# Re-placement of the early-expert buffers in the second-phase SBUF overlay, with added waits in the early GELU stage

A Trainium2 kernel in raw Bass, reviewed for correctness before it was run.

## The reference

~~~python
import numpy as np
import jax
import jax.numpy as jnp
def _softmax(x, axis=-1):
    return jax.nn.softmax(x, axis=axis)
def _gelu(x):
    return jax.nn.gelu(x, approximate=True)
def _silu(x):
    return jax.nn.silu(x)
def _sigmoid(x):
    return jax.nn.sigmoid(x)
def _layernorm(x, axis=-1, eps=1e-05):
    m = jnp.mean(x, axis=axis, keepdims=True)
    v = jnp.var(x, axis=axis, keepdims=True)
    return (x - m) / jnp.sqrt(v + eps)
def _scatter_add(tgt, idx, src, axis=0):
    return tgt.at[idx].add(src)
def _segment_sum(src, seg, n):
    return jax.ops.segment_sum(src, seg, n)
kernel_name = 'mk_adaln_d1_jaxref_r4_f00bca'
def setup_inputs(seed: int=0):
    np.random.seed(seed)
    _w = jnp.asarray
    def _L0_attn_setup():
        import jax, jax.numpy as jnp
        import numpy as np
        EPS = 1e-08
        def _combine(c1, c2):
            a1, b1 = c1
            a2, b2 = c2
            return (a1 * a2, a2 * b1 + b2)
        key = jax.random.key(seed)
        ks = jax.random.split(key, 5)
        B, S, D = (4, 512, 256)
        H = 2 * D
        x = jax.random.normal(ks[0], (B, S, D), dtype=jnp.float32)
        rms_scale = jnp.ones((D,), dtype=jnp.float32)
        split_scale = jax.random.uniform(ks[1], (D,), dtype=jnp.float32)
        W_K = jax.random.normal(ks[2], (D, H), dtype=jnp.float32) * D ** (-0.5)
        W_ugg = jax.random.normal(ks[3], (D, 3 * H), dtype=jnp.float32) * D ** (-0.5)
        W_out = jax.random.normal(ks[4], (H, D), dtype=jnp.float32) * H ** (-0.5)
        return {'x': x, 'rms_scale': rms_scale, 'split_scale': split_scale, 'W_K': W_K, 'W_ugg': W_ugg, 'W_out': W_out}
    _L0_attn_in = _L0_attn_setup()
    def _L0_ffn_setup():
        import jax, jax.numpy as jnp
        import numpy as np
        N_EMBED = 256
        FFN_HIDDEN = 1024
        NUM_EXPERTS = 8
        TOP_K = 2
        key = jax.random.key(seed)
        ks = jax.random.split(key, 8)
        d, f, E = (N_EMBED, FFN_HIDDEN, NUM_EXPERTS)
        s_d = 1.0 / np.sqrt(d)
        s_f = 1.0 / np.sqrt(f)
        return {'x': jax.random.normal(ks[0], (2, 512, d), dtype=jnp.float32), 'Wg': jax.random.uniform(ks[1], (d, E), jnp.float32, -s_d, s_d), 'bg': jax.random.uniform(ks[2], (E,), jnp.float32, -s_d, s_d), 'W1': jax.random.uniform(ks[3], (E, d, f), jnp.float32, -s_d, s_d), 'b1': jax.random.uniform(ks[4], (E, f), jnp.float32, -s_d, s_d), 'W2': jax.random.uniform(ks[5], (E, f, d), jnp.float32, -s_f, s_f), 'b2': jax.random.uniform(ks[6], (E, d), jnp.float32, -s_f, s_f)}
    _L0_ffn_in = _L0_ffn_setup()
    _L0_c = _w((lambda *s: np.random.randn(*s).astype(np.float32) * 0.05)(4, 256))
    _L0_wmod = _w((lambda *s: np.random.randn(*s).astype(np.float32) * 0.05)(256, 6 * 256) * 256 ** (-0.5))
    _d = {'L0_attn_x': _L0_attn_in['x'], 'L0_attn_rms_scale': _L0_attn_in['rms_scale'], 'L0_attn_split_scale': _L0_attn_in['split_scale'], 'L0_attn_W_K': _L0_attn_in['W_K'], 'L0_attn_W_ugg': _L0_attn_in['W_ugg'], 'L0_attn_W_out': _L0_attn_in['W_out'], 'L0_ffn_Wg': _L0_ffn_in['Wg'], 'L0_ffn_bg': _L0_ffn_in['bg'], 'L0_ffn_W1': _L0_ffn_in['W1'], 'L0_ffn_b1': _L0_ffn_in['b1'], 'L0_ffn_W2': _L0_ffn_in['W2'], 'L0_ffn_b2': _L0_ffn_in['b2'], 'L0_c': _L0_c, 'L0_wmod': _L0_wmod}
    _x0 = _d['L0_attn_x']
    _d['L0_attn_x'] = jax.random.normal(jax.random.fold_in(jax.random.key(seed), 1), (4, 1024, 256), dtype=_x0.dtype)
    del _x0
    return _d
def reference(L0_attn_x, L0_attn_rms_scale, L0_attn_split_scale, L0_attn_W_K, L0_attn_W_ugg, L0_attn_W_out, L0_ffn_Wg, L0_ffn_bg, L0_ffn_W1, L0_ffn_b1, L0_ffn_W2, L0_ffn_b2, L0_c, L0_wmod):
    def _L0_attn_ref(x, rms_scale, split_scale, W_K, W_ugg, W_out):
        import jax, jax.numpy as jnp
        import numpy as np
        EPS = 1e-08
        def _combine(c1, c2):
            a1, b1 = c1
            a2, b2 = c2
            return (a1 * a2, a2 * b1 + b2)
        B, S, D = x.shape
        residual = x
        norm = jnp.linalg.norm(x, axis=-1, keepdims=True) * D ** (-0.5)
        xn = rms_scale * x / (norm + EPS) * split_scale
        K = jax.nn.sigmoid(xn @ W_K)
        u, g_in, g_out = jnp.split(xn @ W_ugg, 3, axis=-1)
        u = u * jax.nn.sigmoid(g_in) * (1.0 - K)
        g_out = jax.nn.sigmoid(g_out)
        Kshift = jnp.concatenate([jnp.zeros_like(K[:, :1]), K[:, :-1]], axis=1)
        _, outputs = jax.lax.associative_scan(_combine, (Kshift, u), axis=1)
        y = outputs * g_out @ W_out
        return y + residual
    def _L0_ffn_ref(x, Wg, bg, W1, b1, W2, b2):
        import jax, jax.numpy as jnp
        import numpy as np
        N_EMBED = 256
        FFN_HIDDEN = 1024
        NUM_EXPERTS = 8
        TOP_K = 2
        gate_scores = jax.nn.softmax(x @ Wg + bg, axis=-1)
        topk_scores, topk_idx = jax.lax.top_k(gate_scores, TOP_K)
        topk_scores = topk_scores / (jnp.sum(topk_scores, axis=-1, keepdims=True) + 1e-08)
        onehot = jax.nn.one_hot(topk_idx, NUM_EXPERTS, dtype=x.dtype)
        combine_w = jnp.einsum('bsk,bske->bse', topk_scores, onehot)
        output = jnp.zeros_like(x)
        for e in range(NUM_EXPERTS):
            h = jax.nn.gelu(x @ W1[e] + b1[e])
            y = h @ W2[e] + b2[e]
            output = output + y * combine_w[..., e:e + 1]
        return output
    x = L0_attn_x
    mod = (_silu(L0_c) @ L0_wmod).reshape(L0_c.shape[0], 6, 1, -1)
    sa, ca, ga, sb, cb, gb = (mod[:, 0], mod[:, 1], mod[:, 2], mod[:, 3], mod[:, 4], mod[:, 5])
    ga = (2 * (ga >= 0) - 1) * jnp.maximum(jnp.abs(ga), 0.25)
    gb = (2 * (gb >= 0) - 1) * jnp.maximum(jnp.abs(gb), 0.25)
    h = _layernorm(x, axis=-1) * (1 + ca) + sa
    x = x + ga * _L0_attn_ref(h, L0_attn_rms_scale, L0_attn_split_scale, L0_attn_W_K, L0_attn_W_ugg, L0_attn_W_out)
    h = _layernorm(x, axis=-1) * (1 + cb) + sb
    x = x + gb * _L0_ffn_ref(h, L0_ffn_Wg, L0_ffn_bg, L0_ffn_W1, L0_ffn_b1, L0_ffn_W2, L0_ffn_b2)
    return x
_drawn_inputs = setup_inputs
def setup_inputs(seed=0):
    import zlib
    import numpy as np
    out = dict(_drawn_inputs(seed))
    spreads = {'L0_attn_rms_scale': (1.0, 0.6)}
    factors = {'L0_attn_split_scale': 4.433,
     'L0_attn_W_K': 8.0,
     'L0_ffn_bg': 8.0,
     'L0_ffn_b1': 25.42,
     'L0_ffn_b2': 8.0}
    for name, (base, spread) in spreads.items():
        noise = np.random.default_rng([zlib.crc32(name.encode()), seed]).standard_normal(out[name].shape)
        drawn = base * np.exp(spread * noise) if base else spread * noise
        out[name] = jnp.asarray(drawn.astype(out[name].dtype))
    for name, factor in factors.items():
        out[name] = (out[name] * factor).astype(out[name].dtype)
    return out
~~~

## The kernel before

This version failed with a data race:

~~~text
RaceCondition: Single-core race (core 0)
READ(hb) without proper synchronization with prior op WRITE(gbrE) that updates s_early_gb to 32, but this READ only waited on s_early_gb >= 0. The prior op is SDMA packets on SWDGE queue 0 (qPoolDynamic) engines 0,1,2,3,4,5,6,7,8,9,10,11,12,13,14,15 (#51 on engine 0).
Prior Instruction I-1355 :  PL DMACopy out=[dt.float32@gbrE_set+256:[[1024, 128], [1, 256]]] in=[dt.float32@mod_rows_set:[[256, 24], [1, 256]], dt.int32@xmE_set+13:[[32, 128], [1, 1]], R[Pool_last_index_1353]] queue=qPoolDynamic mode=Copy oob_is_err=True cce_op=AluOpType.bypass single_packet=False ant_dge_precooked=False  update:S[s_early_gb]+=16
Current Instruction I-11649 : DVE TensorTensor wait:S[s_x2_scaled]>=6 out=[dt.float32@x2b_set+1024:[[2048, 128], [1, 512]]] in=[dt.float32@hb_set+3072:[[4096, 128], [1, 512]], dt.float32@yb0_set:[[512, 128], [1, 512]]] op=AluOpType.subtract 
~~~

Parts that the change does not touch are left out, as marked.

~~~python
from contextlib import ExitStack
import concourse.bass as bass
from concourse import mybir
F32 = mybir.dt.float32
F32R = mybir.dt.float32r
BF16 = mybir.dt.bfloat16
I32 = mybir.dt.int32
ALU = mybir.AluOpType
ACT = mybir.ActivationFunctionType
AX = mybir.AxisListType.X
D = 256
H = 512
E = 8
FF = 1024
NF = FF // 128
T = 512
TE = 256
EARLY = 512
EARLY_GROUPS = 5
MW = 8
DW = D + MW
NG = 8
NB = 4
TOK = NG * T
CAP = TOK
MAGIC = 0x5F3759DF
KINDS = (("k_ready", 0), ("in_gated", 2), ("scanned", 1), ("o_gated", 3))
X_LOADED = ("x_loaded0", "x_loaded1", "x_loaded2")
SEMAPHORES = (
    "x_loaded0", "x_loaded1", "x_loaded2", "wk_loaded", "wugg_loaded", "wout_loaded", "wmod_loaded", "wmod2_loaded",
    "vec_loaded", "gate_loaded", "b2_loaded", "const_made", "iota_made", "vec_turned", "vec_copied", "c_sigmoid",
    "c_silu", "scale_made", "mod_made", "mod0_copied", "mod_copied", "mod_guarded", "mod_written", "mod_loaded0",
    "mod_loaded1", "mod_loaded2", "zero_made", "pads_zeroed", "w_high", "w_low", "wout_gated", "b1_copied",
    "x_stats", "x_scaled", "h_ready", "h_squared", "rms_ready", "xn_ready", "xn_turned", "xn_high", "xn_low",
    "hx_ready", "main_done", "in_gated", "k_ready", "out_gated", "u_gated", "w_ready", "scanned",
    "o_gated", "projected", "x2_ready", "x2_stored0", "x2_stored1",
    "x2_stats", "x2_scaled", "x2_scaled_last", "h2_ready", "h2_ready_last", "h2_turned", "h2t_copied", "logits_done",
    "chosen", "ranked", "ranks_read", "places_ready", "sent0", "sent1", "sent2", "counted", "early_counted", "early_known", "early_loaded",
    "early_turned", "early_rows", "early_hidden", "early_gelu", "early_summed", "early_meta", "early_gb", "early_taken",
    "early_ready", "early_sent", "total_counted", "counts_ready", "gate_diff", "gate_sigmoid", "weights_ready", "pad_places", "pads_sent0",
    "pads_sent1", "few_ready", "pads_done", "meta_made", "meta_copied", "gb_loaded", "tick_pool", "tick_sp",
    "raw_loaded0", "raw_loaded1", "split_high1", "split_high2", "split_low1", "split_low2", "rows_loaded",
    "rows_turned", "rows_high", "rows_low", "layer1_done", "gelu_done", "hidden_low", "layer2_done", "y_taken",
    "y_ready", "y_sent0", "y_sent1", "dve_a", "dve_b", "dve_c", "act_own", "pool_own",
)
def build(nc, x, rms, split, W_K, W_ugg, W_out, Wg, bg, W1, b1, W2, b2, c, wmod, out):
    x_rows = x.rearrange("b s d -> (b s) d")
    out_rows = out.rearrange("b s d -> (b s) d")
    Xd = nc.dram_tensor("disp_x", (E * CAP + E * 256, DW), F32, kind="Internal").ap()
    Xm = Xd.rearrange("r (q c) -> (r q) c", c=MW)
    modd = nc.dram_tensor("mod_rows", (NB, 6 * D), F32, kind="Internal").ap()
    def rows(t, g):
        return t[g * T:(g + 1) * T, :].rearrange("(j p) d -> p j d", p=128)
    with ExitStack() as ctx:
        def sb(stack, name, shape, dt=F32):
            return stack.enter_context(nc.sbuf_tensor(name, shape, dt))
        h2all = sb(ctx, "h2all", [128, 4 * NG, DW])
        wraw0 = sb(ctx, "wraw", [128, 4096])
        mb = sb(ctx, "mb", [128, 3, 6 * D])
        x2b = sb(ctx, "x2b", [128, 2, 4, D])
        ident = sb(ctx, "ident", [128, 128])
        upper = sb(ctx, "upper", [128, 128], BF16)
        ones = sb(ctx, "ones", [128, 128], BF16)
        zcol = sb(ctx, "zcol", [128, 1])
        vrow = sb(ctx, "vrow", [76, 128])
        vT = sb(ctx, "vT", [128, 76])
        sv = sb(ctx, "sv", [128, 2])
        sgc = sb(ctx, "sgc", [128, 8])
        scT = sb(ctx, "scT", [128, 2, NB])
        wg = sb(ctx, "wg", [128, 2, E])
        bgb = sb(ctx, "bgb", [128, E])
        ioi = sb(ctx, "ioi", [128, 210], I32)
        iof = sb(ctx, "iof", [128, 210])
        bst = sb(ctx, "bst", [128, 2, 4, 6])
        mv = sb(ctx, "mv", [128, 2, 4, 2])
        nt = sb(ctx, "nt", [128, 8, 4])
        rsn = sb(ctx, "rsn", [128, 2, 2, 4])
        ss = sb(ctx, "ss", [128, 2, 4])
        rin = sb(ctx, "rin", [128, 2, 4])
        rsn2 = sb(ctx, "rsn2", [128, 2, 2, 4])
        Lg = sb(ctx, "Lg", [128, 4, E])
        mx1 = sb(ctx, "mx1", [128, 4])
        mx2 = sb(ctx, "mx2", [128, 4])
        rt = sb(ctx, "rt", [128, 4, 4, E])
        rmin = sb(ctx, "rmin", [128, 4])
        sel = sb(ctx, "sel", [128, 2, 4, E])
        selb = sb(ctx, "selb", [128, 4, E], BF16)
        csum = sb(ctx, "csum", [128, E], BF16)
        pos = sb(ctx, "pos", [128, 2, 4 * NG], I32)
        exw = sb(ctx, "exw", [128, 4, E + 1])
        sgw = sb(ctx, "sgw", [128, 4, E + 1])
        wsum = sb(ctx, "wsum", [128, 2, 4])
        prem = sb(ctx, "prem", [128, 2, MW])
        prex = sb(ctx, "prex", [128, 4, 2, E])
        prei = sb(ctx, "prei", [128, 2, E], I32)
        nf = sb(ctx, "nf", [128, 2, E])
        few = sb(ctx, "few", [128, 1], I32)
        gl = sb(ctx, "gl", [128, 1])
        skip = sb(ctx, "skip", [128, 1])
        skipi = sb(ctx, "skipi", [128, 2], I32)
        ncmp = sb(ctx, "ncmp", [128, 2, E, 14])
        kf2 = sb(ctx, "kf2", [128, 2, E])
        kpk = sb(ctx, "kpk", [128, 2], I32)
        kf = sb(ctx, "kf", [128, E])
        nmint = sb(ctx, "nmint", [128, E], I32)
        tp = [ctx.enter_context(nc.psum_tensor(f"tp{i}", [128, 512], F32)) for i in range(2)]
        mm = [ctx.enter_context(nc.psum_tensor(f"mm{i}", [128, 512], F32)) for i in range(4)]
        yb = [ctx.enter_context(nc.psum_tensor(f"yb{i}", [128, 512], F32)) for i in range(2)]
        with ExitStack() as p1:
            WH = sb(p1, "WH", [128, 2, 2048], F32R)
            WL = sb(p1, "WL", [128, 2, 2048], F32R)
            kb = sb(p1, "kb", [128, 4, T + 1])
            sgi = sb(p1, "sgi", [128, 2, T])
            ob = sb(p1, "ob", [128, T])
            og = sb(p1, "og", [128, 2, T])
            wog = sb(p1, "wog", [128, 2, 4, D])
            cy = sb(p1, "cy", [128, 4])
            wo = sb(p1, "wo", [128, 4, D])
            xnb = sb(p1, "xnb", [128, 4, D])
            xb = sb(p1, "xb", [128, 3, 4, D])
            hb = sb(p1, "hb", [128, 4, 4, D])
            sqj = sb(p1, "sqj", [128, 4, D])
            h2T = sb(p1, "h2T", [128, 2, T])
            xh = sb(p1, "xh", [128, 2, 2, T], F32R)
            xl = sb(p1, "xl", [128, 2, 2, T], F32R)
        with ExitStack() as p2:
            SH = [None, None]
            SL = [None, None]
            for i in range(2):
                SH[i] = sb(p2, f"SH{i}", [128, 4096], F32R)
                SL[i] = sb(p2, f"SL{i}", [128, 4096], F32R)
            xinE = sb(p2, "xinE", [128, 4, DW])
            fE = sb(p2, "fE", [128, 2, EARLY])
            hE = sb(p2, "hE", [128, NF, EARLY])
            gbrE = sb(p2, "gbrE", [128, 4, D])
            xin = sb(p2, "xin", [128, 2, DW])
            xm = sb(p2, "xm", [128, 2, MW])
            tokb = sb(p2, "tokb", [128, 2], I32)
            wsl = sb(p2, "wsl", [128, 3, 2, 2])
            wB = sb(p2, "wB", [128, 2])
            nom = sb(p2, "nom", [128, 2])
            gbr = sb(p2, "gbr", [128, 2, D])
            fh = sb(p2, "fh", [128, 2, TE], F32R)
            fl = sb(p2, "fl", [128, 2, TE], F32R)
            h32 = sb(p2, "h32", [128, 2, TE])
            hh = sb(p2, "hh", [128, NF, TE], F32R)
            hl = sb(p2, "hl", [128, NF, TE], F32R)
            ysb = sb(p2, "ysb", [128, 2, D])
            ytmp = sb(p2, "ytmp", [128, 2, D])
            tokn = sb(p2, "tokn", [128, 2], I32)
            b1T = sb(p2, "b1T", [128, E * NF])
            xmE = sb(p2, "xmE", [128, 4, MW])
            tokE = sb(p2, "tokE", [128, 4], I32)
            wslE = sb(p2, "wslE", [128, 3, 4, 2])
            wE = sb(p2, "wE", [128, 4])
        x2f = x2b[:, :, :, :].rearrange("p a j d -> p (a j d)")
        b2b = x2f.rearrange("p (e d) -> p e d", e=E)
        modr = x2f[0:NB, 0:6 * D]
        mtmp = x2f[0:NB, 6 * D:8 * D].rearrange("p (a d) -> p a d", a=2)
        h2f = h2all[:, :, :].rearrange("p a d -> p (a d)")
        wmod_sb = h2f[:, 0:12 * D].rearrange("p (c n) -> p c n", c=2)
        zfill = h2all[:, 31, :]
        wraw = [wraw0[:, :], h2f[:, 0:4096]]
        ysbE = fE[:, :, :].rearrange("p k (a d) -> p (k a) d", a=2)
        w1raw = wraw0[:, 0:2048].rearrange("p (c n) -> p c n", c=2)
        w2raw = wraw0[:, 2048:4096].rearrange("p (c n) -> p c n", c=NF)
        wat = wraw[0].rearrange("p (c n) -> p c n", c=2)
        em8 = iof[:, 0:32].rearrange("p (j e) -> p j e", j=4)
        ebase = iof[:, 32:64].rearrange("p (j e) -> p j e", j=4)
        thr = iof[:, 64:176].rearrange("p (e m) -> p e m", e=E)
        tq = iof[:, 176:178]
        nom0 = iof[:, 178:180]
        nomE = iof[:, 204:208]
        p32 = iof[:, 196:204].rearrange("p (h i) -> p h i", h=2)
        dump = iof[:, 180:196].rearrange("p (j e) -> p j e", j=2)
        S = {name: ctx.enter_context(nc.semaphore("s_" + name)) for name in SEMAPHORES}
        own = {"dve_a": 0, "dve_b": 0, "dve_c": 0, "act_own": 0, "pool_own": 0}
        def past(e, name, n):
            if n > 0:
                e.wait_ge(S[name], n)
        def bc(ap, j):
            return ap.unsqueeze(1).to_broadcast([128, j, ap.shape[-1]])
        def link(e, ins, name):
            own[name] += 1
            ins.then_inc(S[name], 1)
            e.wait_ge(S[name], own[name])
        def lk(e, ins, name):
            own[name] += 1
            n = own[name]
            ins.then_inc(S[name], 1)
            yield
            e.wait_ge(S[name], n)
        def weave(*chains):
            live = list(chains)
            while live:
                for chain in list(live):
                    if next(chain, "done") == "done":
                        live.remove(chain)
        def mod(b, n):
            return mb[:, b % 3, n * D:(n + 1) * D]
        def kinds_of(part):
            return slice(0, H) if part == 0 else slice(H, 4 * H)
        def at_logits(g):
            return tp[0][:, 0:4 * E] if g < NG - 2 else mm[2][:, 0:4 * E]
        def sent_by(g):
            return "sent0" if g < 4 else "sent1" if g < EARLY_GROUPS else "sent2"
        def at_places(g):
            return tp[0][:, 128:160] if g < NG - 2 else mm[3][:, 0:4 * E]
        def split_high(e, n, q):
            r = slice(q * 512, (q + 1) * 512)
            if q in (0, 4):
                e.wait_ge(S[f"raw_loaded{n % 2}"], 32 * (n // 2 + 1))
            done = S["split_high1" if q < 4 else "split_high2"]
            if q < 4 and n:
                e.tensor_copy(SH[n % 2][:, r], wraw[n % 2][:, r]).then_inc(done, 1)
            else:
                e.activation(SH[n % 2][:, r], wraw[n % 2][:, r], ACT.Copy).then_inc(done, 1)
        def split_low(e, n, q):
            r = slice(q * 512, (q + 1) * 512)
            e.wait_ge(S["split_high1" if q < 4 else "split_high2"], 4 * n + q % 4 + 1)
            e.tensor_tensor(SL[n % 2][:, r], wraw[n % 2][:, r], SH[n % 2][:, r].bitcast(F32), ALU.subtract)\
                .then_inc(S["split_low1" if q < 5 else "split_low2"], 1)
        def split_done(e, n):
            e.wait_ge(S["split_low1"], 5 * (n + 1))
            e.wait_ge(S["split_low2"], 3 * (n + 1))
        def counts_of(e):
            rs = [e.alloc_register(f"counts{h}") for h in range(2)]
            for h in range(2):
                e.reg_load(rs[h], kpk[0:1, h:h + 1])
            return rs
        def count_of(e, rs, n):
            k, half = (e.alloc_register(f"{name}{n}") for name in ("tiles", "half"))
            e.reg_alu(half, rs[n // (E // 2)], 5 * (n % (E // 2)), ALU.logical_shift_right)
            e.reg_alu(k, half, 1, ALU.logical_shift_right)
            e.reg_alu(k, k, 15, ALU.bitwise_and)
            e.reg_alu(half, half, 1, ALU.bitwise_and)
            return e.snap(k, min_val=1, max_val=CAP // TE - 1), half
        def more_tiles(e, rs, n, tile):
            k, half = count_of(e, rs, n)
            with e.Fori(0, k):
                tile(False, 2)
            with e.If_ne(half, 0):
                tile(False, 1)
        def tiles(e, rs, n, tile):
            tile(True, 2)
            more_tiles(e, rs, n, tile)
        def counter(e, engine, names):
            rl = {k: e.alloc_register(f"{engine}_{k}") for k in names}
            for r in rl.values():
                e.reg_mov(r, 0)
# ... lines 251 to 260 left out
        def sp_program(e):
# ... lines 262 to 265 left out
            def load_w2(n):
                raw = wraw[n % 2]
                e.dma_start(raw[:, 2048:4096].rearrange("p (c n) -> p c n", c=NF),
                            W2[n].rearrange("(c p) n -> p c n", p=128)).then_inc(S[f"raw_loaded{n % 2}"], 16)
            e.dma_start(xb[:, 0, :, :], rows(x_rows, 0)).then_inc(S["x_loaded0"], 16)
# ... lines 271 to 298 left out
            def store_x2(g):
                e.wait_ge(S["x2_ready"], g + 1)
                e.dma_start(rows(out_rows, g), x2b[:, g % 2, :, :]).then_inc(S[f"x2_stored{g % 2}"], 16)
            for g in range(NG):
# ... lines 303 to 346 left out
            for n in range(E):
# ... lines 348 to 359 left out
                def tile(first, parts):
                    load(rows_of)
                    if first and n + 2 < E:
                        split_done(e, n)
                        if n == 0:
                            e.wait_ge(S["early_summed"], NF)
                        load_w1(n + 2)
                if n == 0:
# ... lines 368 to 376 left out
        def pool_program(e):
# ... lines 378 to 486 left out
            for j in range(4):
                e.indirect_dma_start(out=gbrE[:, j, :], out_offset=None, in_=modd.rearrange("b (n d) -> (b n) d", d=D),
                                     in_offset=bass.IndirectOffsetOnAxis(ap=xmE[:, j, 5:6].bitcast(I32), axis=0))\
                    .then_inc(S["early_gb"], 16)
# ... lines 491 to 502 left out
                    e.indirect_dma_start(out=gbr[:, j, :], out_offset=None, in_=modd.rearrange("b (n d) -> (b n) d", d=D),
                                         in_offset=bass.IndirectOffsetOnAxis(ap=xm[:, j, 5:6].bitcast(I32), axis=0))\
                        .then_inc(S["gb_loaded"], 16)
            def add(j):
                e.indirect_dma_start(out=out_rows, out_offset=bass.IndirectOffsetOnAxis(ap=tokb[:, j:j + 1], axis=0),
                                     in_=ysb[:, j, :], in_offset=None, compute_op=ALU.add)\
                    .then_inc(S["y_sent1" if j else "y_sent0"], 16)
            e.wait_ge(S["x2_stored0"], 16 * (NG // 2))
            e.wait_ge(S["x2_stored1"], 16 * (NG // 2))
            e.reg_mov(rl["meta_copied"], 1)
            gather()
            e.wait_ge(S["pad_places"], 2)
            e.wait_ge(S["few_ready"], 1)
            r_few = e.alloc_register("pool_few")
            e.reg_load(r_few, few[0:1, 0:1])
            with e.If_ne(r_few, 0):
                for n in range(1, E):
                    pads_put(e, n)
                e.wait_ge(S["pads_sent1"], 32 * (E - 1))
            e.sem_inc(S["pads_done"], 1)
            for j in range(4):
                e.wait_ge(S["early_ready"], j + 1)
                past(e, "early_sent", 16 * j)
                e.indirect_dma_start(out=out_rows, out_offset=bass.IndirectOffsetOnAxis(ap=tokE[:, j:j + 1], axis=0),
                                     in_=ysbE[:, j, :], in_offset=None, compute_op=ALU.add).then_inc(S["early_sent"], 16)
            e.wait_ge(S["early_sent"], 64)
            for n in range(E):
                def tile(first, parts):
                    if first and n + 1 < E:
                        for q in range(5, 8):
                            split_low(e, n + 1, q)
                    due("y_ready", 1)
                    if not (first and n == 0):
                        due("y_sent0", 0)
                        due("y_sent1", 0)
                    add(0)
                    if parts == 2:
                        due("y_ready", 1)
                    gather()
                    if parts == 2:
                        due("y_sent0", 16)
                        add(1)
                        e.reg_add(rl["y_sent1"], rl["y_sent1"], 16)
                    else:
                        e.reg_add(rl["y_sent0"], rl["y_sent0"], 16)
                tiles(e, ks, n, tile)
            due("gb_loaded", 32)
            due("y_sent0", 0)
            due("y_sent1", 0)
        def act_program(e):
            def weights_high(part, k):
                cols = kinds_of(part)
                e.wait_ge(S[("wk_loaded", "wugg_loaded")[part]], 16)
                e.wait_ge(S["scale_made"], 1)
                e.activation(WH[:, k, cols], wat[:, k, cols], ACT.Copy, scale=sv[:, k:k + 1]).then_inc(S["w_high"], 1)
            def mod_rows(n):
                e.wait_ge(S["mod_made"], n + 3)
                e.activation(modr[:, n * 512:(n + 1) * 512], mm[n][0:NB, :], ACT.Copy).then_inc(S["mod_copied"], 1)
            def ln1_scale(g):
                e.wait_ge(S["x_stats"], g + 1)
                past(e, "x2_ready", g - 3)
                for j in range(4):
                    i = e.activation(hb[:, g % 4, j, :], xb[:, g % 3, j, :], ACT.Identity,
                                     scale=rsn[:, g % 2, 0, j:j + 1], bias=rsn[:, g % 2, 1, j:j + 1])
                i.then_inc(S["x_scaled"], 1)
            def ln1_square(g):
                e.wait_ge(S["h_ready"], g + 1)
                past(e, "rms_ready", g - 1)
                past(e, "h_squared", g)
                for j in range(4):
                    i = e.activation(sqj[:, j, :], hb[:, g % 4, j, :], ACT.Square, accum_out=ss[:, g % 2, j:j + 1])
                i.then_inc(S["h_squared"], 1)
            def ln1_xn(g):
                e.wait_ge(S["rms_ready"], g + 1)
                past(e, "xn_turned", 2 * g)
                for j in range(4):
                    i = e.activation(xnb[:, j, :], hb[:, g % 4, j, :], ACT.Copy, scale=rin[:, g % 2, j:j + 1])
                i.then_inc(S["xn_ready"], 1)
            def xn_high(g):
                for k in range(2):
                    e.wait_ge(S["xn_turned"], 2 * g + k + 1)
                    past(e, "main_done", 16 * (g - 1))
                    e.activation(xh[:, g % 2, k, :], tp[k][:, :], ACT.Copy).then_inc(S["xn_high"], 1)
            def gates_in(g, hc):
                n = 4 * g + hc
                past(e, "scanned", n - 3)
                past(e, "k_ready", n - 3)
                link(e, e.activation(kb[:, hc, 0:1], kb[:, hc, T:T + 1] if g % 2 else zcol[:, :], ACT.Copy), "act_own")
                e.wait_ge(S["main_done"], 4 * n + 1)
                e.activation(kb[:, hc, 1:T + 1], mm[0][:, :], ACT.Sigmoid).then_inc(S["k_ready"], 1)
                e.wait_ge(S["main_done"], 4 * n + 2)
                past(e, "u_gated", n - 1)
                e.activation(sgi[:, n % 2, :], mm[1][:, :], ACT.Sigmoid).then_inc(S["in_gated"], 1)
            def gate_out(g, hc):
                n = 4 * g + hc
                e.wait_ge(S["main_done"], 4 * n + 4)
                e.activation(mm[3][:, :], mm[3][:, :], ACT.Sigmoid).then_inc(S["out_gated"], 1)
            def ln2_scale(g):
                e.wait_ge(S["x2_stats"], g + 1)
                e.wait_ge(S["pads_zeroed"], 16 * E)
                for j in range(4):
                    scale, bias = (rsn2[:, g % 2, q, j:j + 1] for q in range(2))
                    i = e.activation(h2all[:, 4 * g + j, 0:D], x2b[:, g % 2, j, :], ACT.Identity, scale=scale, bias=bias)
                i.then_inc(S["x2_scaled"], 1)
            def h2t_copy(g):
                past(e, "logits_done", g)
                for k in range(2):
                    e.wait_ge(S["h2_turned"], 2 * g + k + 1)
                    e.activation(h2T[:, k, :], tp[k][:, :], ACT.Copy).then_inc(S["h2t_copied"], 1)
            def early_rows():
                for k in range(2):
                    e.wait_ge(S["early_turned"], k + 1)
                    e.activation(fE[:, k, :], tp[k][:, :], ACT.Copy).then_inc(S["early_rows"], 1)
            def early_gelu(f):
                e.wait_ge(S["early_hidden"], f + 1)
                e.activation(hE[:, f, :], mm[f % 2][:, :], ACT.Gelu_apprx_tanh, bias=vT[:, f:f + 1])\
                    .then_inc(S["early_gelu"], 1)
            def gate_sigmoid(g):
                e.wait_ge(S["gate_diff"], g + 1)
                past(e, "weights_ready", g)
                e.activation(sgw[:, :, :], exw[:, :, :], ACT.Sigmoid).then_inc(S["gate_sigmoid"], 1)
            e.wait_ge(S["const_made"], 4)
            e.activation(gl[:, :], zcol[:, :], ACT.Sigmoid)
            e.wait_ge(S["vec_turned"], 1)
            e.activation(vT[:, :], tp[0][:, 0:76], ACT.Copy).then_inc(S["vec_copied"], 1)
            e.wait_ge(S["vec_copied"], 1)
            e.activation(sgc[:, :], vT[:, 68:76], ACT.Sigmoid).then_inc(S["c_sigmoid"], 1)
            ln1_scale(0)
            weights_high(0, 0)
            weights_high(0, 1)
            mod_rows(0)
            ln1_square(0)
            weights_high(1, 0)
            weights_high(1, 1)
            ln1_xn(0)
            mod_rows(1)
            mod_rows(2)
            xn_high(0)
            for g in range(NG):
                gates_in(g, 0)
                if g >= 2:
                    h2t_copy(g - 2)
                gate_out(g, 0)
                if g == 0:
                    ln1_scale(1)
                elif g + 2 < NG:
                    ln1_scale(g + 2)
                gates_in(g, 1)
                gate_out(g, 1)
                if g == 0:
                    ln1_square(1)
                elif g + 1 < NG:
                    ln1_xn(g + 1)
                gates_in(g, 2)
                if g >= 2:
                    gate_sigmoid(g - 2)
                gate_out(g, 2)
                if g == 0:
                    ln1_xn(1)
                    ln1_scale(2)
                else:
                    ln2_scale(g - 1)
                gates_in(g, 3)
                if g + 1 < NG:
                    xn_high(g + 1)
                else:
                    early_rows()
                gate_out(g, 3)
                if g + 2 < NG:
                    ln1_square(g + 2)
            g = NG - 1
            h2t_copy(g - 1)
            for f in range(NF):
                if f == NF - 1:
                    h2t_copy(g)
                early_gelu(f)
                split_high(e, 0, f)
            gate_sigmoid(g - 1)
            gate_sigmoid(g)
            e.activation(gl[:, :], zcol[:, :], ACT.Gelu_apprx_tanh)
            rl, due = counter(e, "act", ("layer1_done", "hidden_low", "layer2_done", "rows_turned"))
            def part():
                for k in range(2):
                    due("rows_turned", 1)
                    e.activation(fh[:, k, :], tp[k][:, 0:TE], ACT.Copy).then_inc(S["rows_high"], 1)
            e.reg_mov(rl["rows_turned"], 2)
            e.sem_inc(S["gelu_done"], 4)
            part()
            e.wait_ge(S["counts_ready"], 2)
            e.activation(b1T[:, :], vT[:, 0:64], ACT.Copy).then_inc(S["b1_copied"], 1)
            ks = counts_of(e)
            e.wait_ge(S["b1_copied"], 1)
            for n in range(E):
                def tile(first, parts):
                    c_ = slice(0, 128 * parts)
                    for f in range(NF):
                        due("layer1_done", 1)
                        due("hidden_low", 1)
                        due("layer2_done", 1)
                        bias = b1T[:, n * NF + f:n * NF + f + 1]
                        e.activation(h32[:, f % 2, c_], mm[f % 4][:, c_], ACT.Gelu_apprx_tanh, bias=bias)
                        e.activation(hh[:, f, c_], mm[f % 4][:, c_], ACT.Gelu_apprx_tanh, bias=bias)\
                            .then_inc(S["gelu_done"], 1)
                        if first and n + 1 < E and f >= 4:
                            split_high(e, n + 1, f)
                    part()
                tiles(e, ks, n, tile)
        def pe_program(e):
            def main_part(g, hc, part):
                n = 4 * g + hc
                e.wait_ge(S["xn_low"], 2 * g + 2)
                e.wait_ge(S["w_low"], 4)
                if n == 0:
                    e.wait_ge(S["mod_copied"], 3)
                    e.wait_ge(S["mod0_copied"], 2)
                for q in range(2 * part, 2 * part + 2):
                    emptied, kind = KINDS[q]
                    past(e, emptied, n)
                    c0 = kind * H + hc * 128
                    for k in range(2):
                        for t, (a, b) in enumerate(((WH, xh), (WH, xl), (WL, xh))):
                            i = e.matmul(mm[q][:, :], a[:, k, c0:c0 + 128], b[:, g % 2, k, :],
                                         start=(k == 0 and t == 0), stop=(k == 1 and t == 2))
                    i.then_inc(S["main_done"], 1)
            def main(g, hc):
                main_part(g, hc, 0)
                main_part(g, hc, 1)
            def turn_xn(g):
                e.wait_ge(S["xn_ready"], g + 1)
                e.wait_ge(S["vec_copied"], 1)
                past(e, "xn_low", 2 * g)
# ... lines 734 to 738 left out
            def project(g, hc):
# ... lines 740 to 742 left out
                if hc == 0:
                    past(e, "x2_ready", g)
                for j in range(4):
                    i = e.matmul(yb[j // 2][:, (j % 2) * D:(j % 2 + 1) * D], og[:, n % 2, j * 128:(j + 1) * 128],
# ... lines 747 to 810 left out
            def early_layer2(f):
                e.wait_ge(S["x2_ready"], NG)
                e.wait_ge(S["early_gelu"], f + 1)
                for j in range(4):
                    i = e.matmul(yb[j // 2][:, (j % 2) * D:(j % 2 + 1) * D], hE[:, f, j * 128:(j + 1) * 128],
                                 w2raw[:, f, :], start=(f == 0 and j % 2 == 0), stop=(f == NF - 1),
                                 skip_group_check=True)
                i.then_inc(S["early_summed"], 1)
# ... lines 819 to 865 left out
            logits(g - 1)
            for f in range(NF - 1):
                early_layer1(f)
            turn_h2(g)
            early_layer1(NF - 1)
            rank(g - 1)
            logits(g)
# ... lines 873 to 878 left out
            e.matmul(mm[3][:, 64:64 + E], ones[:, :], csum[:, :], start=True, stop=True).then_inc(S["total_counted"], 1)
            for f in range(3, NF):
                early_layer2(f)
            rl, due = counter(e, "pe", ("gelu_done", "hidden_low", "y_taken", "rows_loaded", "rows_low"))
# ... lines 883 to 888 left out
            e.reg_mov(rl["hidden_low"], 2)
            e.sem_inc(S["layer2_done"], NF)
            turn()
            e.wait_ge(S["counts_ready"], 1)
            ks = []
            for n in range(E):
                s = n % 2
                w1h, w1l = (t[s][:, 0:2048].rearrange("p (c n) -> p c n", c=2) for t in (SH, SL))
                w2h, w2l = (t[s][:, 2048:4096].rearrange("p (c n) -> p c n", c=NF) for t in (SH, SL))
                split_done(e, n)
                def layer1(f, parts):
# ... lines 900 to 905 left out
                def layer2(f, parts):
# ... lines 907 to 909 left out
                    for j in range(parts):
                        for t, (a, b) in enumerate(((hh, w2h), (hh, w2l), (hl, w2h))):
                            i = e.matmul(yb[0][:, j * D:(j + 1) * D], a[:, f, j * 128:(j + 1) * 128], b[:, f, :],
                                         start=(f == 0 and j == 0 and t == 0), stop=(f == NF - 1 and t == 2),
                                         skip_group_check=True)
                    i.then_inc(S["layer2_done"], 1)
                def tile(first, parts):
                    due("rows_low", 2)
                    for f in range(NF):
                        layer1(f, parts)
                        if f >= 4:
                            layer2(f - 4, parts)
                    layer2(NF - 4, parts)
                    if first and n == 0:
                        e.wait_ge(S["counts_ready"], 2)
                        ks.extend(counts_of(e))
                    turn()
                    for f in range(NF - 3, NF):
                        layer2(f, parts)
                tiles(e, ks, n, tile)
        def dve_program(e):
# ... lines 931 to 1003 left out
            def add_y(g):
# ... lines 1005 to 1009 left out
                for q in range(2):
                    i = e.tensor_tensor(x2b[:, g % 2, 2 * q:2 * q + 2, :], hb[:, g % 4, 2 * q:2 * q + 2, :],
                                        yb[q][:, :].rearrange("p (j d) -> p j d", j=2), ALU.subtract)
                i.then_inc(S["x2_ready"], 1)
            def ln2_stats(g):
                e.wait_ge(S["x2_ready"], g + 1)
                yield from moments(x2b[:, g % 2, :, :], 1, rsn2[:, g % 2, :, :], "x2_scaled", g - 1, "x2_stats")
            def top2(g):
# ... lines 1018 to 1124 left out
            def early_out():
                e.wait_ge(S["early_summed"], NF)
                e.wait_ge(S["b2_loaded"], 16)
                for q in range(2):
# ... lines 1129 to 1132 left out
                for j in range(4):
                    e.scalar_tensor_tensor(ysbE[:, j, :], ysbE[:, j, :], wE[:, j:j + 1], gbrE[:, j, :],
                                           ALU.mult, ALU.mult).then_inc(S["early_ready"], 1)
            weave(ln1_stats(0))
# ... lines 1137 to 1197 left out
            e.reg_mov(rl["gelu_done"], 4)
            e.reg_mov(rl["layer2_done"], NF)
            e.reg_mov(rl["dve_c"], own["dve_c"])
            def mark(ins):
# ... lines 1202 to 1216 left out
            for n in range(E):
                if n == 0:
                    e.wait_ge(S["b2_loaded"], 16)
                def tile(first, parts):
# ... lines 1221 to 1230 left out
                    if first:
                        mark(e.tensor_scalar(nom[:, :], nom0, float(n * CAP) if n else skip[:, :], None, ALU.add))
                        due("dve_c", 1)
                    for f in range(NF):
                        due("gelu_done", 1)
                        w_ = slice(0, 128 * parts)
# ... lines 1237 to 1242 left out
                        if first and n == 0 and f == 4:
                            ks.extend(counts_of(e))
                        if first and n == 0 and f == NF - 1:
                            pads_where()
                        if first and n + 1 < E:
# ... lines 1248 to 1256 left out
                    columns()
                    due("layer2_done", NF)
                    e.tensor_tensor(ytmp[:, 0:parts, :], yb[0][:, 0:parts * D].rearrange("p (j d) -> p j d", j=parts),
                                    bc(b2b[:, n, :], parts), ALU.add).then_inc(S["y_taken"], 1)
# ... lines 1261 to 1287 left out
INPUTS = ("L0_attn_x", "L0_attn_rms_scale", "L0_attn_split_scale", "L0_attn_W_K", "L0_attn_W_ugg", "L0_attn_W_out",
          "L0_ffn_Wg", "L0_ffn_bg", "L0_ffn_W1", "L0_ffn_b1", "L0_ffn_W2", "L0_ffn_b2", "L0_c", "L0_wmod")
def kernel(**inputs):
# ... lines 1291 to 1295 left out
    for name in INPUTS:
        a = np.ascontiguousarray(inputs[name])
        arrays["in_" + name] = a
        args.append(nc.dram_tensor("in_" + name, a.shape, mybir.dt.from_np(a.dtype), kind="ExternalInput").ap())
    out = nc.dram_tensor("out_x", (NB, TOK // NB, D), F32, kind="ExternalOutput").ap()
# ... lines 1301 to 1304 left out
~~~

## The change

The second phase reuses the SBUF of the first, and the early pass of expert 0 starts while the last token group is still finishing attention. The gather of the `gb` rows into `gbrE` landed on bytes of `hb` that the last residual step still reads. The change moves `gbrE` ahead of `fE` and `hE`, onto the bytes of `xb`, which die sooner. `hE` therefore slides 4 KiB up over `hb`, and `early_gelu` now waits on `x2_ready` before writing the chunks f=5 to f=7, which lie over the last two `hb` slots.

~~~diff
--- before.py
+++ after.py
@@ -129,11 +129,11 @@
             for i in range(2):
                 SH[i] = sb(p2, f"SH{i}", [128, 4096], F32R)
                 SL[i] = sb(p2, f"SL{i}", [128, 4096], F32R)
             xinE = sb(p2, "xinE", [128, 4, DW])
+            gbrE = sb(p2, "gbrE", [128, 4, D])
             fE = sb(p2, "fE", [128, 2, EARLY])
             hE = sb(p2, "hE", [128, NF, EARLY])
-            gbrE = sb(p2, "gbrE", [128, 4, D])
             xin = sb(p2, "xin", [128, 2, DW])
             xm = sb(p2, "xm", [128, 2, MW])
             tokb = sb(p2, "tokb", [128, 2], I32)
             wsl = sb(p2, "wsl", [128, 3, 2, 2])
@@ -614,8 +614,10 @@
                     e.wait_ge(S["early_turned"], k + 1)
                     e.activation(fE[:, k, :], tp[k][:, :], ACT.Copy).then_inc(S["early_rows"], 1)
             def early_gelu(f):
                 e.wait_ge(S["early_hidden"], f + 1)
+                if f >= 5:
+                    e.wait_ge(S["x2_ready"], NG - (f < NF - 1))
                 e.activation(hE[:, f, :], mm[f % 2][:, :], ACT.Gelu_apprx_tanh, bias=vT[:, f:f + 1])\
                     .then_inc(S["early_gelu"], 1)
             def gate_sigmoid(g):
                 e.wait_ge(S["gate_diff"], g + 1)
~~~

## The check

The check is the build for the chip, then a run in the instruction-level simulator with its race detector on. The run must end, and the outputs must be finite and agree with the reference within bounds. The ways it can end:

A. it passes
B. a data race: two accesses to the same memory (SBUF, PSUM or DRAM) that nothing orders, a PSUM bank conflict among them
C. a semaphore race: a wait that different increments can meet, or an increment or clear that is not ordered with a wait and can change what the wait sees
D. deadlock or hang: instructions wait on each other for ever, whether the build finds the cycle, the simulator stops, or the run times out
E. NaN or inf turns up in an output or on the way
F. wrong values: finite, but they differ from the reference by more than the check allows
G. a read of memory that was never written or still holds another tile's data, or an access out of bounds
H. the build refuses the kernel: no space, an operand or instruction that the hardware rules do not allow, or a check of the builder such as low-precision accumulation
I. the chip stops the program with an error

## The review, before the run

**Overlay arithmetic.** Offsets are bytes per partition from the common base of `p1` and `p2`, unpadded.
- `p1`: `xnb` [63520, 67616), `xb` [67616, 79904), `hb` [79904, 96288).
- `hb` slots are 4096 bytes: slot 2 (group 6) starts at 88096 and slot 3 (group 7) at 92192.
- `p2` after the change: `xinE` [65536, 69760), `gbrE` [69760, 73856), `fE` [73856, 77952), `hE` [77952, 94336). `xin` and everything after it stay in place.

**`hE` chunks against `hb`.** Each f takes 2048 bytes.
- f=4 is [86144, 88192) and touches the first 96 bytes of slot 2.
- f=5 is [88192, 90240), inside slot 2.
- f=6 is [90240, 92288), which is slot 2 plus the first 96 bytes of slot 3.
- f=7 is [92288, 94336), inside slot 3.

The chunks do not line up with the slots. Padding `kb` and `cy` to 32 bytes shrinks the overlap to 64 bytes but does not remove it. The old report confirms this: `gbrE_set+256` (j=1) collided with `hb_set+3072`, and that piece was [91264, 92288), exactly the second half of the new f=6 range.

**Order for slot 2.** `add_y(6)` is its last reader. ACT has already run `ln2_scale(6)`, which waits `x2_stats` at 7, and `ln2_stats(6)` follows `x2_ready` 7. So f=4 and f=5 are safe, and the new wait for 7 adds nothing there.

**Order for slot 3.** `add_y(7)` on DVE reads `hb[:, 3, ...]` and signals `x2_ready` 8.
- f=7 waits for 8, and `h2t_copy(7)` already stands before it.
- f=6 waits `NG - (f < NF - 1)` = 7, which `add_y(6)` satisfies.
- Its other wait, `early_hidden` at 7, comes from PE's `early_layer1(6)`, issued after `logits(6)` and before `turn_h2(7)`. `x2_ready` at NG is waited on only in `early_layer2`, later in PE's order.
- ACT's earlier waits after the loop concern group 6 (`h2_turned` 13 and 14, and `x2_ready` at 7 for f=5), `logits_done` at 6, `raw_loaded0` and `early_hidden`.

No visible line orders DVE's read of `hb_set+3072` before ACT's write of `hE[:, 6, ...]`. The simulated times may be far apart, but the detector asks for a semaphore chain. One possible escape would be DVE producing `h2_ready` 7 after `add_y(7)` in its own order, which would reach ACT through `turn_h2(6)`. That code is not shown.

**`gbrE` on `xb`.** It covers part of slot 0 (group 6) and the first 2144 bytes of slot 1 (group 7). `fE` held these bytes before, and ACT wrote it in `early_rows` without a report, so ACT was ordered after the last `xb` readers. The writer is now a Pool DMA, whose preceding waits are not shown. This is a second, smaller doubt, and it leads to the same kind of failure.

**Other buffers.**
- `fE` now lies on `xb` slots 1 and 2. Slot 2 (group 5) died earlier, so it is safe.
- `hE` f=0 to f=3 lie over `xb` slot 2 and `hb` slots 0 and 1, groups 4 and 5. These are ordered by `ln2_scale`.
- `ysbE` still views `fE`, and the shapes are unchanged.

**Deadlock.** `add_y(7)` needs `project(7,3)`, which PE runs before the early layers and which does not need `early_gelu(5..7)`. The new waits can be met.

**Counts and semaphore races.** No increment is added. `x2_ready` has one producer, DVE, and reaches 8.

**Space, dtypes and numerics.** The total size is the same and no operand changes form. If ACT really wrote first, the first 16 to 24 columns of group 7's residual would be wrong, but the detector would report before any comparison.

**Least trusted place.** The wait for f=6 in `early_gelu`.

A 0.16, B 0.77, C 0.01, D 0.02, E 0.005, F 0.02, G 0.005, H 0.005, I 0.005

Forecast: B.

## The result

The version failed with a data race.

~~~text
RaceCondition: Single-core race (core 0)
WRITE(hE) without proper synchronization with prior op READ(hb) which is DVE instruction #830, but this WRITE is only synchronized with DVE instructions through #823.
Prior Instruction I-11652 : DVE TensorTensor wait:S[s_x2_scaled]>=6 out=[dt.float32@x2b_set+1024:[[2048, 128], [1, 512]]] in=[dt.float32@hb_set+3072:[[4096, 128], [1, 512]], dt.float32@yb0_set:[[512, 128], [1, 512]]] op=AluOpType.subtract 
Current Instruction I-3052 : ACT Activation wait:S[s_x2_ready]>=7 out=[dt.float32@hE_set+3072:[[4096, 128], [1, 512]]] in=[dt.float32@mm0_set:[[512, 128], [1, 512]], dt.float32@vT_set+6:[[76, 128], [1, 1]], 1, 0] func=ActivationFunctionType.Gelu_apprx_tanh  update:S[s_early_gelu]++1
~~~

## The repair

A later version passed the same check. Against the failing version:

~~~diff
--- before.py
+++ after.py
@@ -610,19 +610,19 @@
                     e.wait_ge(S["h2_turned"], 2 * g + k + 1)
                     e.activation(h2T[:, k, :], tp[k][:, :], ACT.Copy).then_inc(S["h2t_copied"], 1)
             def early_rows():
                 for k in range(2):
                     e.wait_ge(S["early_turned"], k + 1)
                     e.activation(fE[:, k, :], tp[k][:, :], ACT.Copy).then_inc(S["early_rows"], 1)
             def early_gelu(f):
                 e.wait_ge(S["early_hidden"], f + 1)
                 if f >= 5:
-                    e.wait_ge(S["x2_ready"], NG - (f < NF - 1))
+                    e.wait_ge(S["x2_ready"], NG)
                 e.activation(hE[:, f, :], mm[f % 2][:, :], ACT.Gelu_apprx_tanh, bias=vT[:, f:f + 1])\
                     .then_inc(S["early_gelu"], 1)
             def gate_sigmoid(g):
                 e.wait_ge(S["gate_diff"], g + 1)
                 past(e, "weights_ready", g)
                 e.activation(sgw[:, :, :], exw[:, :, :], ACT.Sigmoid).then_inc(S["gate_sigmoid"], 1)
             e.wait_ge(S["const_made"], 4)
             e.activation(gl[:, :], zcol[:, :], ACT.Sigmoid)
             e.wait_ge(S["vec_turned"], 1)
~~~

## Why

**The fault.** `early_gelu` uses `e.wait_ge(S["x2_ready"], NG - (f < NF - 1))`. With `NG` 8 and `NF` 8, this is 7 for f=5 and f=6, and 8 only for f=7. The f=6 chunk of `hE` needs 8, because its last bytes lie on `hb` slot 3.

**Arithmetic**, in bytes per partition from the common base of `p1` and `p2`, unpadded:
- `hb` starts at 79904, so slot 3 (`g % 4 == 3`) starts at 92192.
- `gbrE` in its new place ends at 73856, `fE` at 77952, and `hE` starts there.
- Chunk f=6 is [90240, 92288). It overlaps slot 3 in [92192, 92288), which is 96 bytes or 24 fp32 columns. Padding `kb` and `cy` to 32 bytes would leave 64.

The message names the same pair. `hE_set+3072` with 512 elements is f=6, since 6 × 512 = 3072. `hb_set+3072` with `yb0_set` is the q=0 subtract of `add_y` on slot 3. Its output `x2b_set+1024` is the odd half, and its wait `s_x2_scaled` >= 6 fits group 7.

**Events.** `add_y` increments `x2_ready` once per group, on its second subtract. The value 7 therefore covers `add_y(6)` and says nothing about either subtract of `add_y(7)`. All of ACT's waits up to that write, this one included, ordered it after DVE instructions through #823 only, and the read is #830. The tool therefore reports the write as unordered. It reports missing order, not that ACT actually wrote first.

**The repair.** `e.wait_ge(S["x2_ready"], NG)` for f >= 5 makes f=6 wait for the second subtract of `add_y(7)`. The q=0 read comes earlier on the same DVE queue, which the Trainium skill's PSUM page calls strict FIFO. The same page says that an increment attached to an engine instruction fires when that instruction completes. This is a cure: the read is now a real predecessor of the write.

f=5, at [88192, 90240), lies wholly in slot 2, so raising its wait to 8 is stricter than the overlap needs. f=7 waited for 8 already. A narrower form that raises only f=6 follows from the arithmetic, but was not run.

**What has nothing to do with it.** The later version differs from the failing one only in this wait. In that version the same detector therefore found no fault in the new place of `gbrE` over `xb`, the slide of `fE`, or the chunks f=0 to f=4, which have no `x2_ready` wait. Moving `gbrE` did take the Pool gather off `hb`. The same move slid `hE` up by 4096 bytes, which is what put f=6 onto slot 3.

**Not settled.** The allocator's padding is not shown, so the exact overlap width is not pinned. Which instruction #823 is cannot be counted from the printed lines, nor can the simulated gap between the two accesses be known.

## On a chip

It could do harm: the Trainium skill's architecture overview says that the engines run in parallel and synchronise only through semaphores, so ACT could overwrite the first columns of `hb` slot 3 before DVE reads them. By the code, that would corrupt the residual of the first 128 tokens of group 7, with nothing shown that would raise an error. Whether ACT would ever get there first is not shown; it needs DVE to lag behind PE's early layer.

## The review in hindsight

The review named the fault, the chunk and the semaphore value. Two steps decided it: laying `p1` and `p2` out in bytes, and noticing that "The chunks do not line up with the slots", so f=6 spills into slot 3 while its wait evaluates to 7. It checked the layout against the earlier report, whose `gbrE` j=1 piece was the second half of the new f=6 range.

It left one escape open, a chain from DVE through `h2_ready` and `turn_h2(6)`, because those lines were not printed. The run closed it: ACT was synchronised through #823, short of #830. Its second doubt, the Pool DMA into `gbrE` over `xb`, was closed by the later pass.

One small flaw: "the first 16 to 24 columns of group 7's residual would be wrong" is too broad. The overlap reaches only j=0 of the slot, so 128 of the group's 512 tokens.

## What to carry to other kernels

When a buffer is moved inside an overlay of two allocation scopes, recompute the byte range of every buffer that slides with it. Compare each piece with the slots below it at both ends: a piece mostly inside one slot can end a few bytes into the next. Where a wait on a per-group counter is what orders the reuse, it must name the last group whose slot the piece touches, not the one that holds most of it.
